# A change to a kernel

A Trainium2 kernel in raw Bass. Each change is traced through the code before it is run; then its result is given, and at the end why.

## The inputs

From the reference program:

~~~python
kernel_name = 'mk_cond_seq_d2_seqx_r4_11c476'
~~~

The reference program's inputs, by name, type and shape:

~~~text
x: float32 [64, 64, 256]
cond_1024: float32 [64, 256]
mask_BxSxSx11_ik0: int32 [64, 64, 64, 11]
L0_cond_W_self: float32 [256, 512]
L0_cond_b_self: float32 [256]
L0_cond_w_bias: float32 [11]
L0_cond_b_bias: float32 []
L0_cond_Wq: float32 [2, 256, 256]
L0_cond_bq: float32 [2, 256]
L0_cond_Wk: float32 [2, 256, 256]
L0_cond_bk: float32 [2, 256]
L0_cond_Wout: float32 [2, 16, 16, 256]
L0_cond_bout: float32 [2, 256]
L1_cond_Wqkv: float32 [256, 768]
L1_cond_bqkv: float32 [768]
L1_cond_Wproj: float32 [256, 256]
L1_cond_bproj: float32 [256]
L1_cond_W1: float32 [256, 1024]
L1_cond_b1: float32 [1024]
L1_cond_W2: float32 [1024, 256]
L1_cond_b2: float32 [256]
L1_cond_Wt: float32 [256, 1536]
L1_cond_bt: float32 [1536]
L1_cond_g1: float32 [256]
L1_cond_be1: float32 [256]
L1_cond_g2: float32 [256]
L1_cond_be2: float32 [256]
~~~

## The kernel

This version passes the check below. Parts that the changes do not touch are left out, as marked.

~~~python
from contextlib import ExitStack
import numpy as np
import concourse.bass as bass
import concourse.mybir as mybir
F32 = mybir.dt.float32
F32R = mybir.dt.float32r
I32 = mybir.dt.int32
ALU = mybir.AluOpType
ACT = mybir.ActivationFunctionType
AX = mybir.AxisListType
NB = 64
N = 64
T = NB * N
M = 20
L = 11
GB = 4
GT = GB * N
NG = NB // GB
NT = 2 * NG
NEG = -9000000000000000.0
EPS = 1e-05
VEC = {}
_at = 0
# ... lines 24 to 28 left out
NV = _at
BLK = (0, 120, 200)
HEADS = ((0, 6), (6, 12), (12, 16))
ROW0 = (0, 0, 40)
MP = 24
WIN = 96
TERMS = ((0, 0), (0, 1), (1, 0))
def build(nc, xT, adj, condT, wS, wL0, wT, wA, wM1, wM2, vecs, ident_in, own_in, outT):
    scratch = nc.dram_tensor("vw_scratch", [NG, MP, 2 * GB * 256], F32)
    scratch = scratch.ap() if hasattr(scratch, "ap") else scratch
    ctx = ExitStack()
    with ctx:
        def sem(name):
            return ctx.enter_context(nc.semaphore(name))
        def sems(name, n):
            return [sem(f"{name}{i}") for i in range(n)]
        PS = ctx.enter_context(nc.psum_tensor("PS", [128, 8, 512], F32))
        def sb(name, shape, dt=F32, on=ctx):
            return on.enter_context(nc.sbuf_tensor(name, shape, dt))
# ... lines 48 to 51 left out
        half = sb("half", [128, 1])
        cT = sb("cT", [128, 2, 64])
        cE = sb("cE", [128, 2, 64])
        TP = sb("TP", [128, 12, 64])
        mA1, mB1, mA2, mB2 = (sb(n, [128, 2, 64]) for n in ("mA1", "mB1", "mA2", "mB2"))
# ... lines 57 to 59 left out
        X = sb("X", [128, 2, T])
# ... lines 61 to 63 left out
        st = [sb(f"st{i}", [128, 6]) for i in range(2)]
        mv = [sb(f"mv{i}", [128, 2]) for i in range(2)]
        rs = [sb(f"rs{i}", [128, 1]) for i in range(2)]
        vb = [sb(f"vb{i}", [128, 40]) for i in range(2)]
        cd = [sb(f"cd{i}", [128, 40]) for i in range(2)]
        bias = [[sb(f"bias{g}{i}", [128, 40]) for i in range(2)] for g in range(3)]
# ... lines 70 to 105 left out
        with ExitStack() as on:
            w1r = sb("w1r", [128, 2, 2, 1024], F32R, on=on)
            w2r = sb("w2r", [128, 2, 8, 256], F32R, on=on)
            h2 = [sb(f"h2{i}", [128, 2, 2, GT], F32R, on=on) for i in range(2)]
            xn2 = [sb(f"xn2{i}", [128, 256], on=on) for i in range(2)]
            md2 = [sb(f"md2{i}", [128, 2, 128], on=on) for i in range(2)]
            g2 = [sb(f"g2{i}", [128, 2, 8, GT], F32R, on=on) for i in range(2)]
            g32 = [sb(f"g32{i}", [128, 2, GT], on=on) for i in range(2)]
            y2 = sb("y2", [128, 2, GT], on=on)
        wm1, wm2 = wQ, wQ[:, :, :].rearrange("p a (b n) -> p (a b) n", n=256)
        d_c, d_s0, d_s1, d_vec, d_gk, d_gv, d_gq, d_own, d_id, d_t, d_q, d_m1, d_m2, d_out = (
            sem(n) for n in ("d_c", "d_s0", "d_s1", "d_vec", "d_gk", "d_gv", "d_gq", "d_own", "d_id", "d_t", "d_q",
# ... lines 118 to 124 left out
        s_la2, s_lb2, s_m1, s_m2 = (sem(n) for n in ("s_la2", "s_lb2", "s_m1", "s_m2"))
# ... lines 126 to 133 left out
        s_w1l, s_w2l, s_bs2, s_ba2, s_be2, s_xn2, s_md2, s_gh, s_gl, s_y2, s_vo = (
            sem(n) for n in ("s_w1l", "s_w2l", "s_bs2", "s_ba2", "s_be2", "s_xn2", "s_md2", "s_gh", "s_gl", "s_y2",
                             "s_vo"))
# ... lines 137 to 139 left out
        s_w1h, s_w2h, s_hh2, s_g = (sem(n) for n in ("s_w1h", "s_w2h", "s_hh2", "s_g"))
        s_pset, s_zk, s_zv, s_kv, s_sub, s_oa, s_x1, s_vd0 = (
            sem(n) for n in ("s_pset", "s_zk", "s_zv", "s_kv", "s_sub", "s_oa", "s_x1", "s_vd0"))
        s_zk1, s_pw, s_mb, s_hl, s_ol, s_x2 = (sem(n) for n in ("s_zk1", "s_pw", "s_mb", "s_hl", "s_ol", "s_x2"))
        s_pw2, s_mb2, s_hl2, s_x3 = (sem(n) for n in ("s_pw2", "s_mb2", "s_hl2", "s_x3"))
        def v(name, c=0, w=1):
            a = VEC[name][0] + c
            return vec[:, a:a + w]
        def spread(ap, n):
            return ap.unsqueeze(len(ap.shape)).to_broadcast([*ap.shape, n])
        def split2(ap, c=2):
            return ap.rearrange("p (c t) -> p c t", c=c)
# ... lines 152 to 155 left out
        def _(e):
            e.dma_start(cT[:, :, :], condT.rearrange("(c p) b -> p c b", p=128)).then_inc(d_c, 16)
            e.dma_start(wSx[:, 2:4, :], wS[:, 2:4, :]).then_inc(d_s0, 16)
            e.dma_start(xs[0][:, :, :], xTv[:, :, 0:GT]).then_inc(d_x[0], 16)
            e.dma_start(wSx[:, 0:2, :], wS[:, 0:2, :]).then_inc(d_s1, 16)
            e.dma_start(vec[:, :], vecs).then_inc(d_vec, 16)
            e.dma_start(wG[:, :, 512:1024], wL0[:, :, 512:1024]).then_inc(d_gk, 16)
            e.dma_start(ad[0][:, :, :], adjv[:, 0:2, :]).then_inc(d_ad[0], 16)
            e.dma_start(wG[:, :, 1024:1536], wL0[:, :, 1024:1536]).then_inc(d_gv, 16)
            e.dma_start(wG[:, :, 0:512], wL0[:, :, 0:512]).then_inc(d_gq, 16)
            e.dma_start(own[:, :], own_in).then_inc(d_own, 16)
            e.dma_start(ident[:, :], ident_in).then_inc(d_id, 16)
            e.dma_start(xs[1][:, :, :], xTv[:, :, GT:2 * GT]).then_inc(d_x[1], 16)
            e.dma_start(ad[1][:, :, :], adjv[:, 2:4, :]).then_inc(d_ad[1], 16)
            e.dma_start(wt_sb, wT).then_inc(d_t, 16)
            for g in (2, 3):
                e.dma_start(xs[g][:, :, :], xTv[:, :, g * GT:(g + 1) * GT]).then_inc(d_x[g], 16)
            for g in range(NG):
                e.wait_ge(s_kr, g + 1)
                e.wait_ge(s_zk, min(g, 2) + 1)
                for h in range(8):
                    e.dma_start(Kd0[g % 3][16 * h:16 * h + 16, :, :, 20 * h:20 * h + 20].rearrange("p c b m -> p (c b) m"),
                                Kr[g % 3][16 * h:16 * h + 16, :, :].rearrange("p c (b m) -> p (c b) m", m=M)
                                ).then_inc(d_kd0[g % 3], 16)
                e.wait_ge(s_vr, g + 1)
                e.dma_start(scratch[g].rearrange("m (b e) -> b m e", b=GB), Vr[g % 2][:, :]).then_inc(d_vr, 16)
                e.wait_ge(d_vr, 16 * (g + 1))
                if g:
                    e.wait_ge(s_vd0, g)
                    e.wait_ge(s_vd1, g)
                e.dma_start(Vw[:, :, :, :].rearrange("r b d e -> r (b d e)"),
                            scratch[g, 0:M, :].unsqueeze(0).to_broadcast([6, M, 2 * GB * 256])).then_inc(d_vw, 16)
                if g + 2 < NG:
                    e.wait_ge(s_bias, 2 * (g + 1))
                    e.dma_start(ad[g % 2][:, :, :], adjv[:, 2 * g + 4:2 * g + 6, :]).then_inc(d_ad[g % 2], 16)
                if 2 <= g < NG - 2:
                    e.wait_ge(s_x1, 2 * (g - 1))
                    e.dma_start(xs[(g + 2) % 4][:, :, :], xTv[:, :, (g + 2) * GT:(g + 3) * GT]
                                ).then_inc(d_x[(g + 2) % 4], 16)
                if g == 1:
                    e.dma_start(wQ[:, :, :], wA).then_inc(d_q, 16)
            e.wait_ge(s_wal, 2)
            e.dma_start(wm1[:, :, :], wM1).then_inc(d_m1, 16)
            for g in range(NG):
                e.wait_ge(s_k1, g + 1)
                e.wait_ge(s_zk1, min(g, 2) + 1)
                e.wait_ge(s_zd1, min(g, 2) + 1)
                for h in range(8):
                    e.dma_start(
                        Kd1[g % 3][16 * h:16 * h + 16, :, :, 64 * h:64 * h + 64].rearrange("p c b k -> p (c b) k"),
                        k1[g % 2][16 * h:16 * h + 16, :, :].rearrange("p c (b k) -> p (c b) k", k=N)
                    ).then_inc(d_kd1[g % 3], 16)
            e.wait_ge(s_w1l, 2)
            e.dma_start(wm2, wM2).then_inc(d_m2, 16)
            for g in range(NG):
                e.wait_ge(s_x3, g + 1)
                tok = slice(g * GT, (g + 1) * GT)
                e.dma_start(outT.rearrange("(c p) t -> p c t", p=128)[:, :, tok], X[:, :, tok]).then_inc(d_out, 16)
            e.wait_ge(d_out, 16 * NG)
        @block.tensor
        def _(e):
            def dense(k, weights, acts, n=GT):
                for c in range(2):
                    for j in range(2):
                        last = e.matmul(PS[:, k, c * n:(c + 1) * n], weights(j, c), acts(j), start=j == 0, stop=j == 1)
                return last
            def product(out, weights, acts, n):
                for j in range(n):
                    for p, q in TERMS:
                        last = e.matmul(out, weights(p, j), acts(q, j), start=j == 0 and p + q == 0,
                                        stop=j == n - 1 and p == 1)
                return last
            def turn(out, x):
                return e.transpose(out, x, ident[:, :])
            e.wait_ge(d_c, 16)
            e.wait_ge(d_s0, 16)
            dense(0, lambda j, c: wSx[:, 2 + j, c * 128:(c + 1) * 128], lambda j: cT[:, j, :], 64).then_inc(s_qbm, 1)
            for g in range(NG + 2):
                if g < NG:
# ... lines 235 to 319 left out
                def queries(d):
                    if g == 0 and d == 0:
                        e.wait_ge(d_gq, 16)
                    e.wait_ge((s_kr, s_vr)[d], g + 1)
                    dense(d, lambda j, c: wG[:, j, d * 256 + c * 128:d * 256 + (c + 1) * 128],
                          lambda j: sf[g % 3][:, j, :]).then_inc(s_Q, 1)
# ... lines 326 to 391 left out
                def turned(i):
                    t = 2 * (g - 2) + i
                    for c in range(2):
                        e.wait_ge(s_e1, 2 * t + c + 1)
                        if i:
                            e.wait_ge(s_pt1, 2 * (t - 1) + c + 1)
                        elif g >= 3:
                            e.wait_ge(s_y, 2 * (g - 2))
                        for p in range(4):
                            a = turn(PS[:, 6 + c, p * 128:(p + 1) * 128], E1[i][:, c, p * 128:(p + 1) * 128])
                        a.then_inc(s_T1, 1)
                def values(i):
                    if i == 0:
                        e.wait_ge(s_k1, g)
                    else:
                        e.wait_ge(s_q1, 2 * g)
                    product(PS[:, 2 + i, 0:256], lambda p, j: h1[(g - 1) % 2][:, p, j, i * 128:(i + 1) * 128],
                            lambda p, j: wAr[:, p, j, 512:768], 2).then_inc(s_V1, 1)
# ... lines 410 to 450 left out
                        for c in range(2):
                            a = turn(PS[:, 4 + i, c * 128:(c + 1) * 128], o1[i][:, c * 128:(c + 1) * 128])
                        a.then_inc(s_R1, 1)
            for g in range(NG + 2):
                if g < NG:
                    for i in range(2):
                        t = 2 * g + i
                        e.wait_ge(s_x2, NG)
                        if g:
                            e.wait_ge(s_md2, t - 1)
                        for c in range(2):
                            a = turn(PS[:, i, c * 128:(c + 1) * 128], X[:, c, t * 128:(t + 1) * 128])
                        a.then_inc(s_la2, 1)
                def hidden(m):
                    if m == 0:
                        e.wait_ge(s_hl2, 2 * g)
                        if g == 1:
                            e.wait_ge(s_w1l, 2)
                    if g >= 2:
                        e.wait_ge(s_g, 8 * (g - 2) + m + 2)
                    for c in range(2):
                        a = product(PS[:, 2 + m // 2, c * GT:(c + 1) * GT],
                                    lambda p, j: w1r[:, p, j, (m + c) * 128:(m + c + 1) * 128],
                                    lambda p, j: h2[(g - 1) % 2][:, p, j, :], 2)
                    a.then_inc(s_m1, 1)
                def turn_norm(i):
                    t = 2 * g + i
                    e.wait_ge(s_xn2, t + 1)
                    for c in range(2):
                        a = turn(PS[:, i, c * 128:(c + 1) * 128], xn2[i][:, c * 128:(c + 1) * 128])
                    a.then_inc(s_lb2, 1)
                mlp = 1 <= g <= NG
                if mlp:
                    hidden(0)
                    hidden(2)
                if g < NG:
                    turn_norm(0)
                if mlp:
                    hidden(4)
                if g < NG:
                    turn_norm(1)
                if mlp:
                    hidden(6)
                if g >= 2:
                    k = 6 + g % 2
                    if g == 2:
                        e.wait_ge(s_w2l, 2)
                    e.wait_ge(s_gl, 4 * (g - 1))
                    if g >= 4:
                        e.wait_ge(s_y2, 2 * (g - 3))
                    for c in range(2):
                        a = product(PS[:, k, c * GT:(c + 1) * GT], lambda p, j: w2r[:, p, j, c * 128:(c + 1) * 128],
                                    lambda p, j: g2[(g - 2) % 2][:, p, j, :], 8)
                    a.then_inc(s_m2, 1)
        @block.vector
        def _(e):
            def labels(g):
                for i in range(2):
                    t = 2 * g + i
                    av = ad[g % 2][:, i, :].rearrange("p (m l) -> p m l", l=L)
                    e.wait_ge(d_ad[g % 2], 16 * (g // 2 + 1))
                    if t == 0:
                        e.wait_ge(d_vec, 16)
                    e.tensor_tensor(tmp[:, :, :], av, v("wb", 0, L).unsqueeze(1).to_broadcast([128, 40, L]),
                                    ALU.mult).then_inc(s_l1, 1)
                    e.tensor_reduce(cd[i][:, :], av, AX.X, ALU.add).then_inc(s_l3, 1)
                    e.wait_ge(s_l1, t + 1)
                    e.tensor_reduce(vb[i][:, :], tmp[:, :, :], AX.X, ALU.add).then_inc(s_l2, 1)
                    e.wait_ge(s_l3, t + 1)
                    e.tensor_scalar(cd[i][:, :], cd[i][:, :], 0.0, NEG, ALU.is_le, ALU.mult).then_inc(s_l4, 1)
                    e.wait_ge(s_l2, t + 1)
                    e.wait_ge(s_l4, t + 1)
                    e.scalar_tensor_tensor(out=bias[g % 3][i][:, :], in0=vb[i][:, :], scalar=v("bb"), in1=cd[i][:, :],
                                           op0=ALU.add, op1=ALU.add).then_inc(s_bias, 1)
            for i in range(2):
                e.memset(t0[i][:, :, 320:328], 0.0).then_inc(s_setup, 1)
            e.wait_ge(d_vec, 16)
            e.tensor_scalar(bqs[:, 0:4], v("bq0", 0, 4), 0.25, None, ALU.mult).then_inc(s_setup, 1)
            e.tensor_scalar(bqs[:, 4:6], v("bqkv", 0, 2), 0.25, None, ALU.mult).then_inc(s_setup, 1)
            e.tensor_tensor(bo[:, :], v("bo0", 0, 2), v("bo1", 0, 2), ALU.add).then_inc(s_setup, 1)
            e.wait_ge(s_qbm, 1)
            e.tensor_copy(qb[:, :, :], split2(PS[:, 0, 0:128])).then_inc(s_qb, 1)
# ... lines 533 to 567 left out
                def soften(i):
                    t = 2 * (g - 1) + i
                    t3 = [t0[i][:, d, 0:320].rearrange("p (h m) -> p h m", m=M) for d in range(2)]
                    for d in range(2):
                        e.wait_ge(s_S, 2 * t + d + 1)
                        if d == 0:
                            e.wait_ge(s_bias, t + 1)
                        e.tensor_tensor(t3[d], PS[:, 2 + d, 0:320].rearrange("p (h m) -> p h m", m=M),
                                        bias[(g - 1) % 3][i][:, d * M:(d + 1) * M].unsqueeze(1).to_broadcast([128, 16, M]),
                                        ALU.add).then_inc(s_sb, 1)
                        e.wait_ge(s_sb, 2 * t + d + 1)
                        e.tensor_reduce(mx[i][:, d, :], t3[d], AX.X, ALU.max).then_inc(s_mx, 1)
                def weigh(i):
                    t = 2 * (g - 1) + i
                    for d in range(2):
                        acc = PS[:, 6 + d, 0:272].rearrange("p (h e) -> p h e", e=17)
                        e.wait_ge(s_O, 2 * t + d + 1)
                        e.reciprocal(rec[i][:, d, :], acc[:, :, 16]).then_inc(s_rec, 1)
                        e.wait_ge(s_rec, 2 * t + d + 1)
                        e.tensor_tensor(o0[i][:, d, :].rearrange("p (h e) -> p h e", e=16), acc[:, :, 0:16],
                                        spread(rec[i][:, d, :], 16), ALU.mult).then_inc(s_o, 1)
# ... lines 589 to 633 left out
            for g in range(NG + 3):
# ... lines 635 to 655 left out
                def soften1(i):
                    t = 2 * (g - 2) + i
                    for c in range(2):
                        S = PS[:, 4 + c, :].rearrange("p (h k) -> p h k", k=N)
                        m = mx[i][:, 0, 8 * c:8 * c + 8]
                        e.wait_ge(s_S1, 2 * t + c + 1)
                        e.tensor_reduce(m, S, AX.X, ALU.max).then_inc(s_m1x, 1)
                        e.wait_ge(s_m1x, 2 * t + c + 1)
                        e.tensor_tensor(E1[i][:, c, :].rearrange("p (h k) -> p h k", k=N), S, spread(m, N),
                                        ALU.subtract).then_inc(s_d1, 1)
                if 2 <= g <= NG + 1:
                    soften1(0)
                if g < NG:
                    for i in range(2):
                        t = 2 * g + i
                        e.wait_ge(s_pw, t + 1)
                        e.tensor_scalar(xn[i][:, :], PS[:, i, 0:256], mv[i][:, 0:1], rs[i][:, 0:1], ALU.subtract,
                                        ALU.mult).then_inc(s_xn, 1)
                    for i in range(2):
                        t, b0 = 2 * g + i, g * GB + 2 * i
                        e.wait_ge(s_lb, t + 1)
                        e.tensor_tensor(md[i][:, :, :].rearrange("p c (b n) -> p c b n", b=2),
                                        PS[:, i, 0:256].rearrange("p (c b n) -> p c b n", c=2, b=2),
                                        spread(mA1[:, :, b0:b0 + 2], N), ALU.mult).then_inc(s_md, 1)
                if 2 <= g <= NG + 1:
                    soften1(1)
                    for i in range(2):
# ... lines 683 to 687 left out
                        e.tensor_tensor(o1[i][:, :].rearrange("p (h e) -> p h e", e=16), acc[:, :, 0:16],
                                        spread(rec[i][:, 0, :], 16), ALU.mult).then_inc(s_o1, 1)
                    for i in range(2):
                        t = 2 * (g - 2) + i
                        e.wait_ge(s_R1, t + 1)
                        e.tensor_tensor(oTf[i][:, :, :], split2(PS[:, 4 + i, 0:256]), spread(v("bqkv", 4, 2), 128),
                                        ALU.add).then_inc(s_ot, 1)
            e.wait_ge(s_x2, NG)
            for j in range(2):
                e.wait_ge(s_w1h, j + 1)
                e.tensor_tensor(w1r[:, 1, j, :], wm1[:, j, :], w1r[:, 0, j, :], ALU.subtract).then_inc(s_w1l, 1)
            for g in range(NG + 2):
                if g < NG:
                    for i in range(2):
                        t = 2 * g + i
                        e.wait_ge(s_la2, t + 1)
                        e.bn_stats(st[i][:, :], PS[:, i, 0:256]).then_inc(s_bs2, 1)
                        e.wait_ge(s_bs2, t + 1)
                        e.bn_aggr(mv[i][:, :], st[i][:, :]).then_inc(s_ba2, 1)
                        e.wait_ge(s_ba2, t + 1)
                        e.tensor_scalar(mv[i][:, 1:2], mv[i][:, 1:2], EPS, None, ALU.add).then_inc(s_be2, 1)
                    for i in range(2):
                        t = 2 * g + i
                        e.wait_ge(s_pw2, t + 1)
                        e.tensor_scalar(xn2[i][:, :], PS[:, i, 0:256], mv[i][:, 0:1], rs[i][:, 0:1], ALU.subtract,
                                        ALU.mult).then_inc(s_xn2, 1)
                if g == 1:
                    for j in range(2):
                        e.wait_ge(s_w2h, j + 1)
                        e.tensor_tensor(w2r[:, 1, 4 * j:4 * j + 4, :], wm2[:, 4 * j:4 * j + 4, :],
                                        w2r[:, 0, 4 * j:4 * j + 4, :], ALU.subtract).then_inc(s_w2l, 1)
                def split_hidden(q):
                    n, at = 4 * (g - 1) + q, g2[(g - 1) % 2]
                    e.wait_ge(s_g, 2 * (n + 1))
                    e.tensor_copy(at[:, 0, 2 * q:2 * q + 2, :], g32[q % 2][:, :, :]).then_inc(s_gh, 1)
                    e.wait_ge(s_gh, n + 1)
                    e.tensor_tensor(at[:, 1, 2 * q:2 * q + 2, :], g32[q % 2][:, :, :], at[:, 0, 2 * q:2 * q + 2, :],
                                    ALU.subtract).then_inc(s_gl, 1)
                def modulate(i):
                    t, b0 = 2 * g + i, g * GB + 2 * i
                    e.wait_ge(s_lb2, t + 1)
                    e.tensor_tensor(md2[i][:, :, :].rearrange("p c (b n) -> p c b n", b=2),
                                    PS[:, i, 0:256].rearrange("p (c b n) -> p c b n", c=2, b=2),
                                    spread(mA2[:, :, b0:b0 + 2], N), ALU.mult).then_inc(s_md2, 1)
                mlp = 1 <= g <= NG
                if mlp:
                    split_hidden(0)
                    split_hidden(1)
                if g < NG:
                    modulate(0)
                if mlp:
                    split_hidden(2)
                if g < NG:
                    modulate(1)
                if mlp:
                    split_hidden(3)
                if g >= 2:
                    e.wait_ge(s_m2, g - 1)
                    if g >= 3:
                        e.wait_ge(s_x3, g - 2)
                    for c in range(2):
                        e.scalar_tensor_tensor(
                            out=y2[:, c, :].rearrange("p (b n) -> p b n", n=N),
                            in0=PS[:, 6 + g % 2, c * GT:(c + 1) * GT].rearrange("p (b n) -> p b n", n=N),
                            scalar=v("b2", c), in1=spread(TP[:, 10 + c, (g - 2) * GB:(g - 1) * GB], N), op0=ALU.add,
                            op1=ALU.mult).then_inc(s_y2, 1)
        @block.scalar
        def _(e):
            e.wait_ge(d_c, 16)
            e.activation(cE[:, :, :], cT[:, :, :], ACT.Exp, scale=-1.0).then_inc(s_ce, 1)
            for g in range(NG + 2):
# ... lines 759 to 767 left out
                def exps(i):
                    t = 2 * (g - 1) + i
                    for d in range(2):
                        e.wait_ge(s_sub, 2 * t + d + 1)
                        e.activation(t0[i][:, d, 0:320], t0[i][:, d, 0:320], ACT.Exp).then_inc(s_p, 1)
                def evict(i):
                    t = 2 * (g - 1) + i
                    for d in range(2):
                        e.wait_ge(s_T, 2 * t + d + 1)
                        e.activation(PT0[i][:, d, :], PS[:, 4 + d, 0:384], ACT.Copy).then_inc(s_pt, 1)
                def queries(d):
                    e.wait_ge(s_Q, 2 * g + d + 1)
                    if g == 0:
                        e.wait_ge(s_setup, 5)
                    for c in range(2):
                        a = e.activation(Q0[g % 3][:, d, c, :], PS[:, d, c * GT:(c + 1) * GT], ACT.Identity,
                                         bias=bqs[:, 2 * d + c:2 * d + c + 1], scale=0.25)
                    a.then_inc(s_q0, 1)
# ... lines 786 to 807 left out
            for g in range(NG + 3):
                def exps1(i):
                    t = 2 * (g - 2) + i
                    for c in range(2):
                        e.wait_ge(s_d1, 2 * t + c + 1)
                        e.activation(E1[i][:, c, :], E1[i][:, c, :], ACT.Exp).then_inc(s_e1, 1)
                def evict1(i):
                    t = 2 * (g - 2) + i
                    for c in range(2):
                        e.wait_ge(s_T1, 2 * t + c + 1)
                        e.activation(PT1[i][:, 4 * c:4 * c + 4, :], PS[:, 6 + c, :].rearrange("p (j t) -> p j t", t=128),
                                     ACT.Copy).then_inc(s_pt1, 1)
# ... lines 820 to 828 left out
                if g < NG:
                    for i in range(2):
                        t = 2 * g + i
                        e.wait_ge(s_mb, t + 1)
                        e.activation(h1[g % 2][:, 0, :, i * 128:(i + 1) * 128], md[i][:, :, :], ACT.Copy).then_inc(s_hh, 1)
                if 2 <= g <= NG + 1:
                    exps1(1)
# ... lines 836 to 847 left out
                if 2 <= g <= NG + 1:
                    evict1(1)
                    for i in range(2):
                        t = 2 * (g - 2) + i
                        e.wait_ge(s_ot, t + 1)
                        e.activation(oT[g % 2][:, 0, :, i * 128:(i + 1) * 128], oTf[i][:, :, :], ACT.Copy).then_inc(s_oh, 1)
            e.wait_ge(s_x2, NG)
            e.wait_ge(d_m1, 16)
            for j in range(2):
                e.activation(w1r[:, 0, j, :], wm1[:, j, :], ACT.Copy).then_inc(s_w1h, 1)
            for g in range(NG + 2):
                if g == 1:
                    e.wait_ge(d_m2, 16)
                    for j in range(2):
                        e.activation(w2r[:, 0, 4 * j:4 * j + 4, :], wm2[:, 4 * j:4 * j + 4, :], ACT.Copy).then_inc(s_w2h, 1)
                def gelus(q):
                    n = 4 * (g - 1) + q
                    e.wait_ge(s_m1, n + 1)
                    if n >= 2:
                        e.wait_ge(s_gl, n - 1)
                    for c in range(2):
                        e.activation(g32[q % 2][:, c, :], PS[:, 2 + q, c * GT:(c + 1) * GT], ACT.Gelu,
                                     bias=v("b1", 2 * q + c)).then_inc(s_g, 1)
                def norm_high(i):
                    t = 2 * g + i
                    e.wait_ge(s_mb2, t + 1)
                    e.activation(h2[g % 2][:, 0, :, i * 128:(i + 1) * 128], md2[i][:, :, :], ACT.Copy).then_inc(s_hh2, 1)
                mlp = 1 <= g <= NG
                if mlp:
                    gelus(0)
                    gelus(1)
                if g < NG:
                    norm_high(0)
                if mlp:
                    gelus(2)
                if g < NG:
                    norm_high(1)
                if mlp:
                    gelus(3)
        @block.gpsimd
        def _(e):
            e.memset(half[:, :], -0.5).then_inc(s_pset, 1)
            e.memset(ones[:, :], 1.0).then_inc(s_pset, 1)
            for s in range(3):
                e.memset(Kd0[s][:, :, :, :], 0.0).then_inc(s_zk, 1)
                e.memset(Vd0[s][:, :, :, :], 0.0).then_inc(s_zv, 1)
            for g in range(NG + 2):
# ... lines 895 to 899 left out
                if g >= 2:
                    for i in range(2):
                        t = 2 * (g - 2) + i
                        e.wait_ge(s_relu, t + 1)
                        e.tensor_tensor(X[:, :, t * 128:(t + 1) * 128], u0[i][:, :, :],
                                        xs[(g - 2) % 4][:, :, i * 128:(i + 1) * 128], ALU.add).then_inc(s_x1, 1)
                if 1 <= g <= NG:
                    for i in range(2):
                        t = 2 * (g - 1) + i
                        for d in range(2):
                            t3 = t0[i][:, d, 0:320].rearrange("p (h m) -> p h m", m=M)
                            e.wait_ge(s_mx, 2 * t + d + 1)
                            e.tensor_tensor(t3, t3, spread(mx[i][:, d, :], M), ALU.subtract).then_inc(s_sub, 1)
                    for i in range(2):
                        t = 2 * (g - 1) + i
                        e.wait_ge(s_o, 2 * t + 2)
                        e.tensor_tensor(o0[i][:, 0, :], o0[i][:, 0, :], o0[i][:, 1, :], ALU.add).then_inc(s_oa, 1)
                if g < NG:
# ... lines 918 to 920 left out
                    e.tensor_tensor(Vd0[s][0:120, 0, :, :].rearrange("p b (h e) -> p b h e", e=17)[:, :, :, 0:16],
                                    Vw[:, :, 0, :].rearrange("p b (h e) -> p b h e", e=16),
                                    own[0:120, :].rearrange("p (h e) -> p h e", e=16).unsqueeze(1).to_broadcast(
                                        [120, GB, 16, 16]), ALU.mult).then_inc(s_vd0, 1)
            for s in range(3):
                e.memset(Kd1[s][:, 0, :, :], 0.0).then_inc(s_zk1, 1)
            for g in range(NG + 3):
                if g >= 3:
                    tok = slice((g - 3) * GT, (g - 2) * GT)
                    e.wait_ge(s_y, 2 * (g - 2))
                    e.tensor_tensor(X[:, :, tok], X[:, :, tok], y1[:, :, :], ALU.add).then_inc(s_x2, 1)
                if g < NG:
                    for i in range(2):
                        t = 2 * g + i
                        e.wait_ge(s_be, t + 1)
                        e.tensor_tensor(rs[i][:, :], mv[i][:, 1:2], half[:, :], ALU.pow).then_inc(s_pw, 1)
                    for i in range(2):
                        t, b0 = 2 * g + i, g * GB + 2 * i
                        m4 = md[i][:, :, :].rearrange("p c (b n) -> p c b n", b=2)
                        e.wait_ge(s_md, t + 1)
                        e.tensor_tensor(m4, m4, spread(mB1[:, :, b0:b0 + 2], N), ALU.add).then_inc(s_mb, 1)
                        e.wait_ge(s_hh, t + 1)
                        e.tensor_tensor(h1[g % 2][:, 1, :, i * 128:(i + 1) * 128], md[i][:, :, :],
                                        h1[g % 2][:, 0, :, i * 128:(i + 1) * 128], ALU.subtract).then_inc(s_hl, 1)
                if 2 <= g <= NG + 1:
                    for i in range(2):
                        t = 2 * (g - 2) + i
                        e.wait_ge(s_oh, t + 1)
                        e.tensor_tensor(oT[g % 2][:, 1, :, i * 128:(i + 1) * 128], oTf[i][:, :, :],
                                        oT[g % 2][:, 0, :, i * 128:(i + 1) * 128], ALU.subtract).then_inc(s_ol, 1)
            for g in range(NG + 2):
                if g < NG:
                    for i in range(2):
                        t = 2 * g + i
                        e.wait_ge(s_be2, t + 1)
                        e.tensor_tensor(rs[i][:, :], mv[i][:, 1:2], half[:, :], ALU.pow).then_inc(s_pw2, 1)
                    for i in range(2):
                        t, b0 = 2 * g + i, g * GB + 2 * i
                        m4 = md2[i][:, :, :].rearrange("p c (b n) -> p c b n", b=2)
                        e.wait_ge(s_md2, t + 1)
                        e.tensor_tensor(m4, m4, spread(mB2[:, :, b0:b0 + 2], N), ALU.add).then_inc(s_mb2, 1)
                        e.wait_ge(s_hh2, t + 1)
                        e.tensor_tensor(h2[g % 2][:, 1, :, i * 128:(i + 1) * 128], md2[i][:, :, :],
                                        h2[g % 2][:, 0, :, i * 128:(i + 1) * 128], ALU.subtract).then_inc(s_hl2, 1)
                if g >= 2:
                    tok = slice((g - 2) * GT, (g - 1) * GT)
                    e.wait_ge(s_y2, 2 * (g - 1))
                    e.tensor_tensor(X[:, :, tok], X[:, :, tok], y2[:, :, :], ALU.add).then_inc(s_x3, 1)
def kernel(**inputs):
    import concourse.bacc as bacc
    from concourse.bass_utils import run_bass_kernel_spmd
    a = {k: np.asarray(x) for k, x in inputs.items()}
    def chunks(w):
        return np.ascontiguousarray(w.reshape(-1, 128, w.shape[1]).transpose(1, 0, 2))
    def column(b):
        return b.reshape(-1, 128).T
    x = a["x"].reshape(T, 256)
    adj = a["mask_BxSxSx11_ik0"]
    adj2 = np.concatenate([adj[:, :, :M, :].reshape(T, M * L),
                           adj[:, :M, :, :].transpose(0, 2, 1, 3).reshape(T, M * L)], axis=1)
    Wq, Wk, Wo = a["L0_cond_Wq"], a["L0_cond_Wk"], a["L0_cond_Wout"]
    wL0 = np.concatenate([Wq[0].T, Wq[1].T, Wk[0].T, Wk[1].T, Wo[0].reshape(256, 256).T, Wo[1].reshape(256, 256).T],
                         axis=1)
    cols = [column(a["L0_cond_b_self"])]
    for n in ("bq", "bk", "bout"):
        cols += [column(a["L0_cond_" + n][0]), column(a["L0_cond_" + n][1])]
    for n in ("bqkv", "bproj", "b1", "b2", "bt", "g1", "be1", "g2", "be2"):
        cols.append(column(a["L1_cond_" + n]))
    cols.append(np.broadcast_to(a["L0_cond_w_bias"].reshape(1, L), (128, L)))
    cols.append(np.broadcast_to(a["L0_cond_b_bias"].reshape(1, 1), (128, 1)))
    own = np.zeros((128, 256), np.float32)
    for c, (h0, h1) in enumerate(HEADS):
        for h in range(h0, h1):
            row = ROW0[c] + M * (h - h0)
            own[row:row + M, 16 * h:16 * h + 16] = 1.0
    arrays = {
        "xT": x.T, "adj": adj2, "condT": a["cond_1024"].T,
        "wS": chunks(a["L0_cond_W_self"].T), "wL0": chunks(wL0), "wT": chunks(a["L1_cond_Wt"]),
        "wA": chunks(np.concatenate([a["L1_cond_Wqkv"], a["L1_cond_Wproj"]], axis=1)),
        "wM1": chunks(a["L1_cond_W1"]), "wM2": chunks(a["L1_cond_W2"]),
        "vecs": np.concatenate(cols, axis=1), "ident": np.eye(128, dtype=np.float32), "own": own,
    }
    nc = bacc.Bacc("TRN2", target_bir_lowering=False, num_devices=1)
    arrays = {"in_" + k: np.ascontiguousarray(w) for k, w in arrays.items()}
    args = [nc.dram_tensor(k, w.shape, mybir.dt.from_np(w.dtype), kind="ExternalInput").ap() for k, w in arrays.items()]
    outT = nc.dram_tensor("out_0", (256, T), F32, kind="ExternalOutput").ap()
    build(nc, *args, outT)
    r = run_bass_kernel_spmd(nc, [arrays], core_ids=[0])
    return np.ascontiguousarray(r.results[0]["out_0"].T).reshape(NB, N, 256)
~~~

## The check

Each version is built for the chip and then run in the instruction-level simulator with its race detector on. The run must end, and the outputs must be finite and agree with the reference within bounds. A version can fail by a data race, a semaphore race, a deadlock, NaN or inf, wrong values, a read of memory that it has not written, or a refusal by the build. The simulator fills memory that was never written with NaN and refuses most reads of bytes that still belong to an earlier tile.

## Change 1, to the kernel above

~~~diff
--- before.py
+++ after.py
@@ -17,6 +17,8 @@
 GT = GB * N
 NG = NB // GB
 NT = 2 * NG
+HT = 512
+NH = T // HT
 NEG = -9000000000000000.0
 EPS = 1e-05
 VEC = {}
@@ -106,12 +108,12 @@
         with ExitStack() as on:
             w1r = sb("w1r", [128, 2, 2, 1024], F32R, on=on)
             w2r = sb("w2r", [128, 2, 8, 256], F32R, on=on)
-            h2 = [sb(f"h2{i}", [128, 2, 2, GT], F32R, on=on) for i in range(2)]
+            h2 = [sb(f"h2{i}", [128, 2, 2, HT], F32R, on=on) for i in range(2)]
             xn2 = [sb(f"xn2{i}", [128, 256], on=on) for i in range(2)]
             md2 = [sb(f"md2{i}", [128, 2, 128], on=on) for i in range(2)]
-            g2 = [sb(f"g2{i}", [128, 2, 8, GT], F32R, on=on) for i in range(2)]
-            g32 = [sb(f"g32{i}", [128, 2, GT], on=on) for i in range(2)]
-            y2 = sb("y2", [128, 2, GT], on=on)
+            g2 = sb("g2", [128, 2, 8, HT], F32R, on=on)
+            g32 = [sb(f"g32{i}", [128, HT], on=on) for i in range(2)]
+            y2 = sb("y2", [128, 2, HT], on=on)
         wm1, wm2 = wQ, wQ[:, :, :].rearrange("p a (b n) -> p (a b) n", n=256)
         d_c, d_s0, d_s1, d_vec, d_gk, d_gv, d_gq, d_own, d_id, d_t, d_q, d_m1, d_m2, d_out = (
             sem(n) for n in ("d_c", "d_s0", "d_s1", "d_vec", "d_gk", "d_gv", "d_gq", "d_own", "d_id", "d_t", "d_q",
@@ -207,11 +209,12 @@
                     ).then_inc(d_kd1[g % 3], 16)
             e.wait_ge(s_w1l, 2)
             e.dma_start(wm2, wM2).then_inc(d_m2, 16)
-            for g in range(NG):
-                e.wait_ge(s_x3, g + 1)
-                tok = slice(g * GT, (g + 1) * GT)
-                e.dma_start(outT.rearrange("(c p) t -> p c t", p=128)[:, :, tok], X[:, :, tok]).then_inc(d_out, 16)
-            e.wait_ge(d_out, 16 * NG)
+            for k in range(2 * NH):
+                g, c = k // 2, k % 2
+                e.wait_ge(s_x3, k + 1)
+                tok = slice(g * HT, (g + 1) * HT)
+                e.dma_start(outT[c * 128:(c + 1) * 128, tok], X[:, c, tok]).then_inc(d_out, 16)
+            e.wait_ge(d_out, 32 * NH)
         @block.tensor
         def _(e):
             def dense(k, weights, acts, n=GT):
@@ -451,57 +454,46 @@
                         for c in range(2):
                             a = turn(PS[:, 4 + i, c * 128:(c + 1) * 128], o1[i][:, c * 128:(c + 1) * 128])
                         a.then_inc(s_R1, 1)
-            for g in range(NG + 2):
-                if g < NG:
-                    for i in range(2):
-                        t = 2 * g + i
-                        e.wait_ge(s_x2, NG)
-                        if g:
-                            e.wait_ge(s_md2, t - 1)
-                        for c in range(2):
-                            a = turn(PS[:, i, c * 128:(c + 1) * 128], X[:, c, t * 128:(t + 1) * 128])
-                        a.then_inc(s_la2, 1)
+            for g in range(NH + 1):
+                def turn_in(i):
+                    t = 4 * g + i
+                    e.wait_ge(s_x2, NG)
+                    if t >= 2:
+                        e.wait_ge(s_md2, t - 1)
+                    for c in range(2):
+                        a = turn(PS[:, i % 2, c * 128:(c + 1) * 128], X[:, c, t * 128:(t + 1) * 128])
+                    a.then_inc(s_la2, 1)
+                def turn_norm(i):
+                    t = 4 * g + i
+                    e.wait_ge(s_xn2, t + 1)
+                    for c in range(2):
+                        a = turn(PS[:, i % 2, c * 128:(c + 1) * 128], xn2[i % 2][:, c * 128:(c + 1) * 128])
+                    a.then_inc(s_lb2, 1)
                 def hidden(m):
+                    n = 8 * (g - 1) + m
                     if m == 0:
-                        e.wait_ge(s_hl2, 2 * g)
+                        e.wait_ge(s_hl2, 4 * g)
                         if g == 1:
                             e.wait_ge(s_w1l, 2)
-                    if g >= 2:
-                        e.wait_ge(s_g, 8 * (g - 2) + m + 2)
-                    for c in range(2):
-                        a = product(PS[:, 2 + m // 2, c * GT:(c + 1) * GT],
-                                    lambda p, j: w1r[:, p, j, (m + c) * 128:(m + c + 1) * 128],
-                                    lambda p, j: h2[(g - 1) % 2][:, p, j, :], 2)
-                    a.then_inc(s_m1, 1)
-                def turn_norm(i):
-                    t = 2 * g + i
-                    e.wait_ge(s_xn2, t + 1)
-                    for c in range(2):
-                        a = turn(PS[:, i, c * 128:(c + 1) * 128], xn2[i][:, c * 128:(c + 1) * 128])
-                    a.then_inc(s_lb2, 1)
-                mlp = 1 <= g <= NG
-                if mlp:
-                    hidden(0)
-                    hidden(2)
-                if g < NG:
-                    turn_norm(0)
-                if mlp:
-                    hidden(4)
-                if g < NG:
-                    turn_norm(1)
-                if mlp:
-                    hidden(6)
-                if g >= 2:
-                    k = 6 + g % 2
-                    if g == 2:
+                    if n >= 4:
+                        e.wait_ge(s_g, n - 3)
+                    product(PS[:, 2 + m % 4, :], lambda p, j: w1r[:, p, j, m * 128:(m + 1) * 128],
+                            lambda p, j: h2[(g - 1) % 2][:, p, j, :], 2).then_inc(s_m1, 1)
+                for m in range(8):
+                    if g:
+                        hidden(m)
+                    if g < NH and m % 2 == 0:
+                        for i in (0, 1) if m < 4 else (2, 3):
+                            (turn_in, turn_norm)[m // 2 % 2](i)
+                if g:
+                    if g == 1:
                         e.wait_ge(s_w2l, 2)
-                    e.wait_ge(s_gl, 4 * (g - 1))
-                    if g >= 4:
-                        e.wait_ge(s_y2, 2 * (g - 3))
-                    for c in range(2):
-                        a = product(PS[:, k, c * GT:(c + 1) * GT], lambda p, j: w2r[:, p, j, c * 128:(c + 1) * 128],
-                                    lambda p, j: g2[(g - 2) % 2][:, p, j, :], 8)
-                    a.then_inc(s_m2, 1)
+                    for c in range(2):
+                        if g >= 2:
+                            e.wait_ge(s_y2, 2 * (g - 2) + c + 1)
+                        e.wait_ge(s_gl, 8 * g)
+                        product(PS[:, 6 + c, :], lambda p, j: w2r[:, p, j, c * 128:(c + 1) * 128],
+                                lambda p, j: g2[:, p, j, :], 8).then_inc(s_m2, 1)
         @block.vector
         def _(e):
             def labels(g):
@@ -696,60 +688,64 @@
             for j in range(2):
                 e.wait_ge(s_w1h, j + 1)
                 e.tensor_tensor(w1r[:, 1, j, :], wm1[:, j, :], w1r[:, 0, j, :], ALU.subtract).then_inc(s_w1l, 1)
-            for g in range(NG + 2):
-                if g < NG:
-                    for i in range(2):
-                        t = 2 * g + i
-                        e.wait_ge(s_la2, t + 1)
-                        e.bn_stats(st[i][:, :], PS[:, i, 0:256]).then_inc(s_bs2, 1)
-                        e.wait_ge(s_bs2, t + 1)
-                        e.bn_aggr(mv[i][:, :], st[i][:, :]).then_inc(s_ba2, 1)
-                        e.wait_ge(s_ba2, t + 1)
-                        e.tensor_scalar(mv[i][:, 1:2], mv[i][:, 1:2], EPS, None, ALU.add).then_inc(s_be2, 1)
-                    for i in range(2):
-                        t = 2 * g + i
-                        e.wait_ge(s_pw2, t + 1)
-                        e.tensor_scalar(xn2[i][:, :], PS[:, i, 0:256], mv[i][:, 0:1], rs[i][:, 0:1], ALU.subtract,
-                                        ALU.mult).then_inc(s_xn2, 1)
-                if g == 1:
-                    for j in range(2):
-                        e.wait_ge(s_w2h, j + 1)
-                        e.tensor_tensor(w2r[:, 1, 4 * j:4 * j + 4, :], wm2[:, 4 * j:4 * j + 4, :],
-                                        w2r[:, 0, 4 * j:4 * j + 4, :], ALU.subtract).then_inc(s_w2l, 1)
-                def split_hidden(q):
-                    n, at = 4 * (g - 1) + q, g2[(g - 1) % 2]
-                    e.wait_ge(s_g, 2 * (n + 1))
-                    e.tensor_copy(at[:, 0, 2 * q:2 * q + 2, :], g32[q % 2][:, :, :]).then_inc(s_gh, 1)
+            for g in range(NH + 1):
+                def stats(i):
+                    t = 4 * g + i
+                    e.wait_ge(s_la2, t + 1)
+                    e.bn_stats(st[i % 2][:, :], PS[:, i % 2, 0:256]).then_inc(s_bs2, 1)
+                    e.wait_ge(s_bs2, t + 1)
+                    e.bn_aggr(mv[i % 2][:, :], st[i % 2][:, :]).then_inc(s_ba2, 1)
+                    e.wait_ge(s_ba2, t + 1)
+                    e.tensor_scalar(mv[i % 2][:, 1:2], mv[i % 2][:, 1:2], EPS, None, ALU.add).then_inc(s_be2, 1)
+                def normalize(i):
+                    t = 4 * g + i
+                    e.wait_ge(s_pw2, t + 1)
+                    e.tensor_scalar(xn2[i % 2][:, :], PS[:, i % 2, 0:256], mv[i % 2][:, 0:1], rs[i % 2][:, 0:1],
+                                    ALU.subtract, ALU.mult).then_inc(s_xn2, 1)
+                def modulate(i):
+                    t, b0 = 4 * g + i, g * 8 + 2 * i
+                    e.wait_ge(s_lb2, t + 1)
+                    if t >= 2:
+                        e.wait_ge(s_hl2, t - 1)
+                    e.tensor_tensor(md2[i % 2][:, :, :].rearrange("p c (b n) -> p c b n", b=2),
+                                    PS[:, i % 2, 0:256].rearrange("p (c b n) -> p c b n", c=2, b=2),
+                                    spread(mA2[:, :, b0:b0 + 2], N), ALU.mult).then_inc(s_md2, 1)
+                def split_hidden(m):
+                    n = 8 * (g - 1) + m
+                    e.wait_ge(s_g, n + 1)
+                    if m == 0 and g >= 2:
+                        e.wait_ge(s_m2, 2 * (g - 1))
+                    e.tensor_copy(g2[:, 0, m, :], g32[m % 2][:, :]).then_inc(s_gh, 1)
                     e.wait_ge(s_gh, n + 1)
-                    e.tensor_tensor(at[:, 1, 2 * q:2 * q + 2, :], g32[q % 2][:, :, :], at[:, 0, 2 * q:2 * q + 2, :],
-                                    ALU.subtract).then_inc(s_gl, 1)
-                def modulate(i):
-                    t, b0 = 2 * g + i, g * GB + 2 * i
-                    e.wait_ge(s_lb2, t + 1)
-                    e.tensor_tensor(md2[i][:, :, :].rearrange("p c (b n) -> p c b n", b=2),
-                                    PS[:, i, 0:256].rearrange("p (c b n) -> p c b n", c=2, b=2),
-                                    spread(mA2[:, :, b0:b0 + 2], N), ALU.mult).then_inc(s_md2, 1)
-                mlp = 1 <= g <= NG
-                if mlp:
-                    split_hidden(0)
-                    split_hidden(1)
-                if g < NG:
-                    modulate(0)
-                if mlp:
-                    split_hidden(2)
-                if g < NG:
-                    modulate(1)
-                if mlp:
-                    split_hidden(3)
-                if g >= 2:
-                    e.wait_ge(s_m2, g - 1)
-                    if g >= 3:
-                        e.wait_ge(s_x3, g - 2)
-                    for c in range(2):
+                    e.tensor_tensor(g2[:, 1, m, :], g32[m % 2][:, :], g2[:, 0, m, :], ALU.subtract).then_inc(s_gl, 1)
+                for m in range(8):
+                    if g < NH and m % 4 == 0:
+                        stats(m // 2)
+                        stats(m // 2 + 1)
+                    if g:
+                        split_hidden(m)
+                    if g < NH and m % 4 == 0:
+                        normalize(m // 2)
+                        normalize(m // 2 + 1)
+                    if g < NH and m % 4 == 2:
+                        modulate(m // 2 - 1)
+                        modulate(m // 2)
+                    if g == 0 and m == 4:
+                        e.wait_ge(d_m2, 16)
+                        for j in range(2):
+                            e.wait_ge(s_w2h, j + 1)
+                            e.tensor_tensor(w2r[:, 1, 4 * j:4 * j + 4, :], wm2[:, 4 * j:4 * j + 4, :],
+                                            w2r[:, 0, 4 * j:4 * j + 4, :], ALU.subtract).then_inc(s_w2l, 1)
+                if g:
+                    for c in range(2):
+                        k = 2 * (g - 1) + c
+                        e.wait_ge(s_m2, k + 1)
+                        if k >= 2:
+                            e.wait_ge(s_x3, k - 1)
                         e.scalar_tensor_tensor(
                             out=y2[:, c, :].rearrange("p (b n) -> p b n", n=N),
-                            in0=PS[:, 6 + g % 2, c * GT:(c + 1) * GT].rearrange("p (b n) -> p b n", n=N),
-                            scalar=v("b2", c), in1=spread(TP[:, 10 + c, (g - 2) * GB:(g - 1) * GB], N), op0=ALU.add,
+                            in0=PS[:, 6 + c, :].rearrange("p (b n) -> p b n", n=N),
+                            scalar=v("b2", c), in1=spread(TP[:, 10 + c, (g - 1) * 8:g * 8], N), op0=ALU.add,
                             op1=ALU.mult).then_inc(s_y2, 1)
         @block.scalar
         def _(e):
@@ -855,35 +851,27 @@
             e.wait_ge(d_m1, 16)
             for j in range(2):
                 e.activation(w1r[:, 0, j, :], wm1[:, j, :], ACT.Copy).then_inc(s_w1h, 1)
-            for g in range(NG + 2):
-                if g == 1:
+            for g in range(NH + 1):
+                def gelu(m):
+                    n = 8 * (g - 1) + m
+                    e.wait_ge(s_m1, n + 1)
+                    if n >= 2:
+                        e.wait_ge(s_gl, n - 1)
+                    e.activation(g32[m % 2][:, :], PS[:, 2 + m % 4, :], ACT.Gelu, bias=v("b1", m)).then_inc(s_g, 1)
+                def norm_high(i):
+                    t = 4 * g + i
+                    e.wait_ge(s_mb2, t + 1)
+                    e.activation(h2[g % 2][:, 0, :, i * 128:(i + 1) * 128], md2[i % 2][:, :, :], ACT.Copy).then_inc(s_hh2, 1)
+                for m in range(8):
+                    if g:
+                        gelu(m)
+                    if g < NH and m % 4 == 3:
+                        norm_high(m // 2 - 1)
+                        norm_high(m // 2)
+                if g == 0:
                     e.wait_ge(d_m2, 16)
                     for j in range(2):
                         e.activation(w2r[:, 0, 4 * j:4 * j + 4, :], wm2[:, 4 * j:4 * j + 4, :], ACT.Copy).then_inc(s_w2h, 1)
-                def gelus(q):
-                    n = 4 * (g - 1) + q
-                    e.wait_ge(s_m1, n + 1)
-                    if n >= 2:
-                        e.wait_ge(s_gl, n - 1)
-                    for c in range(2):
-                        e.activation(g32[q % 2][:, c, :], PS[:, 2 + q, c * GT:(c + 1) * GT], ACT.Gelu,
-                                     bias=v("b1", 2 * q + c)).then_inc(s_g, 1)
-                def norm_high(i):
-                    t = 2 * g + i
-                    e.wait_ge(s_mb2, t + 1)
-                    e.activation(h2[g % 2][:, 0, :, i * 128:(i + 1) * 128], md2[i][:, :, :], ACT.Copy).then_inc(s_hh2, 1)
-                mlp = 1 <= g <= NG
-                if mlp:
-                    gelus(0)
-                    gelus(1)
-                if g < NG:
-                    norm_high(0)
-                if mlp:
-                    gelus(2)
-                if g < NG:
-                    norm_high(1)
-                if mlp:
-                    gelus(3)
         @block.gpsimd
         def _(e):
             e.memset(half[:, :], -0.5).then_inc(s_pset, 1)
@@ -948,24 +936,24 @@
                         e.wait_ge(s_oh, t + 1)
                         e.tensor_tensor(oT[g % 2][:, 1, :, i * 128:(i + 1) * 128], oTf[i][:, :, :],
                                         oT[g % 2][:, 0, :, i * 128:(i + 1) * 128], ALU.subtract).then_inc(s_ol, 1)
-            for g in range(NG + 2):
-                if g < NG:
-                    for i in range(2):
-                        t = 2 * g + i
-                        e.wait_ge(s_be2, t + 1)
-                        e.tensor_tensor(rs[i][:, :], mv[i][:, 1:2], half[:, :], ALU.pow).then_inc(s_pw2, 1)
-                    for i in range(2):
-                        t, b0 = 2 * g + i, g * GB + 2 * i
-                        m4 = md2[i][:, :, :].rearrange("p c (b n) -> p c b n", b=2)
+            for g in range(NH + 1):
+                for i0 in (0, 2) if g < NH else ():
+                    for i in (i0, i0 + 1):
+                        e.wait_ge(s_be2, 4 * g + i + 1)
+                        e.tensor_tensor(rs[i % 2][:, :], mv[i % 2][:, 1:2], half[:, :], ALU.pow).then_inc(s_pw2, 1)
+                    for i in (i0, i0 + 1):
+                        t, b0 = 4 * g + i, g * 8 + 2 * i
+                        m4 = md2[i % 2][:, :, :].rearrange("p c (b n) -> p c b n", b=2)
                         e.wait_ge(s_md2, t + 1)
                         e.tensor_tensor(m4, m4, spread(mB2[:, :, b0:b0 + 2], N), ALU.add).then_inc(s_mb2, 1)
                         e.wait_ge(s_hh2, t + 1)
-                        e.tensor_tensor(h2[g % 2][:, 1, :, i * 128:(i + 1) * 128], md2[i][:, :, :],
+                        e.tensor_tensor(h2[g % 2][:, 1, :, i * 128:(i + 1) * 128], md2[i % 2][:, :, :],
                                         h2[g % 2][:, 0, :, i * 128:(i + 1) * 128], ALU.subtract).then_inc(s_hl2, 1)
-                if g >= 2:
-                    tok = slice((g - 2) * GT, (g - 1) * GT)
-                    e.wait_ge(s_y2, 2 * (g - 1))
-                    e.tensor_tensor(X[:, :, tok], X[:, :, tok], y2[:, :, :], ALU.add).then_inc(s_x3, 1)
+                if g:
+                    for c in range(2):
+                        k, tok = 2 * (g - 1) + c, slice((g - 1) * HT, g * HT)
+                        e.wait_ge(s_y2, k + 1)
+                        e.tensor_tensor(X[:, c, tok], X[:, c, tok], y2[:, c, :], ALU.add).then_inc(s_x3, 1)
 def kernel(**inputs):
     import concourse.bacc as bacc
     from concourse.bass_utils import run_bass_kernel_spmd
~~~

### Trace

1. Hunks in the diff's order.
 - Constants: `HT = 512`, `NH = T // HT` = 8.
 - SBUF: `h2` widens to HT, `g2` becomes one buffer of HT columns, `g32` becomes [128, 512] twice, `y2` widens.
 - Sync queue: 16 half stores, each on `s_x3`, with `d_out` ending at 32*NH = 256.
 - Tensor: the MLP loop runs over NH + 1 trips with `turn_in`, `turn_norm` and `hidden`, using banks 0-1, 2-5 and 6-7.
 - Vector: `stats`, `normalize`, `modulate`, `split_hidden`; the w2r low part moves into g == 0, m == 4.
 - Scalar: `gelu`, `norm_high`; the w2r high part moves to the end of trip g == 0.
 - GpSimd: the rs, md2 and h2 work goes in pairs, and the X update is split by c.

2. Space, in bytes per partition. h2 goes from 16384 to 2*2*2*512*4 = 16384*1... recounted: one old h2 is 2*2*256*4 = 4096, two are 8192; the new pair is 16384, a growth of 8192. g2 was 2*(2*8*256*4) = 32768 and is now 2*8*512*4 = 32768. g32 was 2*2048 and stays 2*2048. y2 goes from 2048 to 4096. The growth is 10240 in a scope opened by `with ExitStack() as on:`. Scope total: w1r 16384, w2r 16384, h2 16384, xn2 2048, md2 2048, g2 32768, g32 4096, y2 4096, which is 94208. The permanent buffers and the other scopes are partly left out, so no full total can be formed. This stays a small open risk.

3. PSUM shapes. `PS[:, 2 + m % 4, :]` is 512 fp32, exactly one 2 KiB bank, the most that the Trainium skill's PSUM page allows one matmul output. `PS[:, 6 + c, :]` is the same. Each `product` starts its own bank, so no second open group shares a bank. Legal.

4. Start of trip g = 0 on the tensor queue. `(turn_in, turn_norm)[m // 2 % 2](i)` gives m = 0: turn_in(0), turn_in(1); m = 2: turn_norm(0), turn_norm(1); m = 4: turn_in(2), turn_in(3); m = 6: turn_norm(2), turn_norm(3). turn_in(2) has t = 2 and waits `s_md2` >= 1; turn_in(3) waits >= 2. turn_norm(i) waits `s_xn2` >= i + 1.

5. Vector at g = 0.
 - m = 0: stats(0), stats(1), then normalize(0), normalize(1), which wait `s_pw2` 1 and 2.
 - m = 2: `m % 4 == 2` gives modulate(0), modulate(1), raising `s_md2` to 2.
 - m = 4: stats(2), stats(3), normalize(2), normalize(3), then the block `if g == 0 and m == 4:`.
 - m = 6: modulate(2), modulate(3).
 Is the first pair met? GpSimd raises `s_pw2` to 2 on `s_be2` 1 and 2, both from stats. Tensor then turns xn2, `s_lb2` reaches 2, and modulate(0) and modulate(1) run. modulate has no `s_hl2` wait for t < 2. This half closes.

6. GpSimd and Scalar for the first pair. GpSimd with i0 = 0 waits `s_md2` >= 1, adds mB2 and raises `s_mb2` to 1, then waits `s_hh2` >= 1. Scalar at m = 3 runs norm_high(0), waiting `s_mb2` >= 1, and raises `s_hh2`. GpSimd finishes h2 for t = 0 and does t = 1 likewise; norm_high(1) closes on `s_mb2` 2. `s_hl2` reaches 2.

7. Buffer reuse into the second pair. Could pow for t = 2 overwrite rs[0] before normalize(0) reads it? It waits `s_be2` >= 3; that follows `s_la2` >= 3, which follows `s_md2` >= 1 through turn_in(2), and `s_md2` 1 follows `s_lb2` 1 and so `s_xn2` 1. Ordered. Bank 0 is rewritten by turn_in(2) only after modulate(0) has read it, by the same `s_md2` wait. xn2[0] is rewritten after `s_pw2` 3, behind turn_norm(0) on the same chain.

8. Second pair, vector at m = 4. stats(2) and stats(3) run on `s_la2` 3 and 4. GpSimd with i0 = 2 raises `s_pw2` to 3 and 4, and normalize(2), normalize(3) run. GpSimd then stops at `e.wait_ge(s_md2, t + 1)` with t = 2, so `s_md2` >= 3, and the count stands at 2. Vector now enters the w2r block: `e.wait_ge(d_m2, 16)`, then `e.wait_ge(s_w2h, j + 1)`, so `s_w2h` >= 1.

9. Can `d_m2` arrive? The sync queue waits `s_w1l` 2, raised by vector before the loop, and then loads wm2. Yes, 16 arrives.

10. Can `s_w2h` reach 1? Its only printed increments are Scalar's `w2r[:, 0, ...]` copies under `if g == 0:`, which stands after the `for m in range(8)` loop. Before it, at m = 7, `g < NH and m % 4 == 3` calls norm_high(2) and norm_high(3). norm_high(2) waits `s_mb2` >= 3.

11. Can `s_mb2` reach 3? Only GpSimd's add for t = 2 raises it, after `s_md2` >= 3. Only modulate(2) raises `s_md2` to 3, and vector issues that at m = 6, after the w2r block at m = 4 where it is stopped. The ring is: vector needs `s_w2h` 1 from Scalar; Scalar needs `s_mb2` 3 from GpSimd; GpSimd needs `s_md2` 3 from vector. Does any engine hold an alternative source? Vector's first `modulate` pair gives only 2, and no other line increments these semaphores in the printed code. Each queue executes its stream in order, so the ring never opens. In the earlier code Scalar's w2h copies stood first in trip g = 1, ahead of that trip's norm_high, and no such ring existed.

12. Remaining places, briefly.
 - hidden(m) waits `s_g` >= n - 3, so bank 2 + m % 4 has been read by gelu n - 4.
 - gelu(m) waits `s_gl` >= n - 1, which frees g32[m % 2].
 - g2's rewrite waits `s_m2` 2*(g - 1), after both products of the trip before.
 - y2[:, c] waits `s_x3` >= k - 1, which covers the update k - 2 of the same c.
 - The X update writes group g - 1, whose turn_in reads are finished by the dependence chain to `s_m2`.
 - Stores: k + 1 for 16 halves, and the `d_out` total is 16*16 = 256.
 These agree, but most are never reached.

13. Weighing. The ring of steps 8 to 11 is met in the first MLP trip on every schedule; nothing in timing alters it. The space total cannot be summed and remains a lesser possibility of a refusal. The expected outcome is a run that stalls with vector, Scalar and GpSimd waiting on one another, with tensor and sync behind them.

Verdict before the run: it deadlocks (chance of passing: 2 in 100).

### Result

The version deadlocked.

~~~text
DeadlockException: Deadlock detected!
simulate(): machine quiescent with 26 timeline(s) still parked — deadlock:
  core 0 I-10738: parked on SemWait { wait: SyncWait { sync_type: semaphore, id: 193, ant_name: Some("s_md2"), wait_mode: sem_ge_imm, wait_value: Some(3), wait_reg: None }, receive_overhead_ns: 35 }
  core 0 I-4982: parked on SemWait { wait: SyncWait { sync_type: semaphore, id: 232, ant_name: Some("s_hl2"), wait_mode: sem_ge_imm, wait_value: Some(4), wait_reg: None }, receive_overhead_ns: 12 }
  core 0 I-556: parked on SemWait { wait: SyncWait { sync_type: semaphore, id: 233, ant_name: Some("s_x3"), wait_mode: sem_ge_imm, wait_value: Some(1), wait_reg: None }, receive_overhead_ns: 0 }
[cut]
~~~

## Trying a fix

Of the ring that step 11 found, the message shows one link: `s_md2` >= 3 parks GpSimd for t = 2. Behind the ring, `s_hl2` >= 4 parks `hidden(0)` of trip 1, and `s_x3` >= 1 parks the first store. The message is cut there. Vector must issue `modulate(2)` and `modulate(3)` before waiting `s_w2h`.

~~~diff
--- before.py
+++ after.py
@@ -731,5 +731,5 @@
                         modulate(m // 2 - 1)
                         modulate(m // 2)
-                    if g == 0 and m == 4:
+                    if g == 0 and m == 7:
                         e.wait_ge(d_m2, 16)
                         for j in range(2):
~~~

With the block at m = 7, `s_md2` reaches 4 first, so GpSimd, `norm_high(2)` and `norm_high(3)` finish and Scalar raises `s_w2h`. Tensor asks for `s_w2l` 2 only at the end of trip 1, so no new ring forms. The build passed, so space is no longer a risk. The remaining risk is a race hidden in the never-reached trips. Their counts, recounted for `s_g`, `s_gl`, `s_m2`, `s_y2` and `s_x3`, agree. Chance of passing: 90 in 100.

The patched version passed the check.

The patched version passed, which bears out the ring and the recounted orders in the simulator; it was not run on a chip. The patch cures the fault and keeps the change, giving up only the low part's place ahead of `modulate(2)`. "Vector must issue" overstates: Scalar's copies placed before its m loop would also open the ring, since `d_m2` needs only `s_w1l` 2. No other printed place needs mending.

## Why change 1 failed

A wait opens only if its producer can reach the increment, and each engine runs its stream in order. Before the change, Scalar's w2r copies stood first in trip g = 1, ahead of that trip's `norm_high`, so vector's wait on `s_w2h` rested on no later `modulate`. A chip would hang too, since the Trainium skill's page on debugging hangs lists unsatisfiable semaphore waits as a usual cause (not run).

The trace in hindsight. Steps 8 to 11 decided it, and they hold.

Step 2 first gives 16384 for the old h2 pair, which is wrong, and corrects it to 8192 in the same step. It left the space total open because buffers are left out; the simulator ran, so the build found room and that doubt is settled.

The checks of step 12 concern work that the failing run mostly did not reach; the patched version keeps those lines and passed. The trace named no second fault, and the run of the patched version showed none.

To carry over. When a wait, or the instruction whose increment it needs, is moved within an engine's stream, check at the new places that nothing the producer must pass before that increment depends, directly or through other engines, on work the consumer issues after its wait.
